# A change to a kernel

A Trainium2 kernel in raw Bass. Each change is traced through the code before it is run; then its result is given, and at the end why.

## The inputs

From the reference program:

~~~python
kernel_name = 'mk_adaln_d1_jaxref_r4_151434'
_drawn_inputs = setup_inputs
def setup_inputs(seed: int=0):
    np.random.seed(seed)
    _w = jnp.asarray
    def _L0_attn_setup():
        import jax, jax.numpy as jnp
        import numpy as np
        import math
        B, S, DIM, HEADS = (2, 512, 256, 16)
        def _alibi_slopes(n_heads):
            def pow2_slopes(n):
                start = 2 ** (-2 ** (-(math.log2(n) - 3)))
                return [start * start ** i for i in range(n)]
            if math.log2(n_heads).is_integer():
                slopes = pow2_slopes(n_heads)
            else:
                closest = 2 ** math.floor(math.log2(n_heads))
                slopes = pow2_slopes(closest)
                slopes += pow2_slopes(2 * closest)[0::2][:n_heads - closest]
            return np.asarray(slopes, dtype=np.float32).reshape(n_heads, 1, 1)
        key = jax.random.key(seed)
        k1, k2, k3 = jax.random.split(key, 3)
        x = jax.random.normal(k1, (B, S, DIM), dtype=jnp.float32)
        W_qkv = jax.random.normal(k2, (3 * DIM, DIM), dtype=jnp.float32) * 0.02
        W_o = jax.random.normal(k3, (DIM, DIM), dtype=jnp.float32) * 0.02
        return {'x': x, 'W_qkv': W_qkv, 'W_o': W_o}
    _L0_attn_in = _L0_attn_setup()
    def _L0_ffn_setup():
        import jax, jax.numpy as jnp
        import numpy as np
        D_MODEL = 256
        D_HIDDEN = 1024
        N_EXPERTS = 8
        B, S = (2, 512)
        key = jax.random.key(seed)
        ks = jax.random.split(key, 4)
        sd = 1.0 / np.sqrt(D_MODEL)
        sh = 1.0 / np.sqrt(D_HIDDEN)
        return {'x': jax.random.normal(ks[0], (B, S, D_MODEL), dtype=jnp.float32), 'Wg': jax.random.normal(ks[1], (D_MODEL, N_EXPERTS), dtype=jnp.float32) * sd, 'bg': jnp.zeros((N_EXPERTS,), dtype=jnp.float32), 'W1': jax.random.normal(ks[2], (N_EXPERTS, D_MODEL, D_HIDDEN), dtype=jnp.float32) * sd, 'b1': jnp.zeros((N_EXPERTS, D_HIDDEN), dtype=jnp.float32), 'W2': jax.random.normal(ks[3], (N_EXPERTS, D_HIDDEN, D_MODEL), dtype=jnp.float32) * sh, 'b2': jnp.zeros((N_EXPERTS, D_MODEL), dtype=jnp.float32)}
    _L0_ffn_in = _L0_ffn_setup()
    _L0_c = _w((lambda *s: np.random.randn(*s).astype(np.float32) * 0.05)(2, 256))
    _L0_wmod = _w((lambda *s: np.random.randn(*s).astype(np.float32) * 0.05)(256, 6 * 256) * 256 ** (-0.5))
    _d = {'L0_attn_x': _L0_attn_in['x'], 'L0_attn_W_qkv': _L0_attn_in['W_qkv'], 'L0_attn_W_o': _L0_attn_in['W_o'], 'L0_ffn_Wg': _L0_ffn_in['Wg'], 'L0_ffn_bg': _L0_ffn_in['bg'], 'L0_ffn_W1': _L0_ffn_in['W1'], 'L0_ffn_b1': _L0_ffn_in['b1'], 'L0_ffn_W2': _L0_ffn_in['W2'], 'L0_ffn_b2': _L0_ffn_in['b2'], 'L0_c': _L0_c, 'L0_wmod': _L0_wmod}
    _x0 = _d['L0_attn_x']
    _d['L0_attn_x'] = jax.random.normal(jax.random.fold_in(jax.random.key(seed), 1), (2, 2048, 256), dtype=_x0.dtype)
    del _x0
    return _d
def setup_inputs(seed=0):
    import zlib
    import numpy as np
    out = dict(_drawn_inputs(seed))
    spreads = {'L0_ffn_bg': (0.0, 0.1), 'L0_ffn_b1': (0.0, 0.465), 'L0_ffn_b2': (0.0, 0.321)}
    factors = {'L0_attn_W_qkv': 3.097, 'L0_attn_W_o': 3.676}
    for name, (base, spread) in spreads.items():
        noise = np.random.default_rng([zlib.crc32(name.encode()), seed]).standard_normal(out[name].shape)
        drawn = base * np.exp(spread * noise) if base else spread * noise
        out[name] = jnp.asarray(drawn.astype(out[name].dtype))
    for name, factor in factors.items():
        out[name] = (out[name] * factor).astype(out[name].dtype)
    return out
~~~

## The kernel

This version passes the check below. Parts that the changes do not touch are left out, as marked.

~~~python
import concourse.bass as bass
from concourse import mybir
from contextlib import ExitStack
import numpy as np
fp32 = mybir.dt.float32
bf16 = mybir.dt.bfloat16
i32 = mybir.dt.int32
ALU = mybir.AluOpType
ACT = mybir.ActivationFunctionType
AX = mybir.AxisListType
P = 128
B, S, D, H = 2, 2048, 256, 16
HD = D // H
KC = D // P
NTOK = B * S
CH = 512
TPC = CH // P
NCH = NTOK // CH
CPB = S // CH
NT = NTOK // P
G = 4
NG = H // G
HW = 32
NIT = B * NG
E, F = 8, 1024
# ... lines 26 to 31 stand in the diff
NU = NCH * NF
NPARTS = 5
# ... lines 34 to 37 left out
R_MAX = R_POS + 3
R_ALL = R_MAX + 3
PIECE = 1024
LAG = 0.55
SLACK = 0.02
ROWS_AFTER, NORM_AFTER = 6, 6
# ... lines 44 to 51 stand in the diff
    out = []
    for c in range(CPB):
        for t in range(TPC):
            n = (c * TPC + t + 1) * P
            whole, rest = divmod(n, PIECE)
# ... lines 57 to 64 left out
def products(k):
    c, t, j0, nh, i, k0, k1, last = PIECES[k]
    return [(j, (j - j0) * seat(k1 - k0) - k0, a, min(a + CH, k1), last and min(a + CH, k1) == k1)
            for j in range(j0, j0 + nh) for a in range(k0, k1, CH)]
PIECES = max_pieces()
NP = len(PIECES)
# ... lines 71 to 83 left out
def round_order():
    hop = 190
    first = before_lag()
    ones = [(k // NP, k % NP, i) for k in range(first, first + NP) for i in range(len(products(k % NP)))]
# ... lines 88 to 96 left out
    exps, reads, sums = [0.0, 0.0], [0.0, 0.0], [0.0, 0.0]
    step_end = [0.0] * (NS + 1)
    for _ in range(2):
# ... lines 100 to 141 left out
    core = [("part" if i < len(products(k)) - 1 else "max", 0, k, i)[:4 if i < len(products(k)) - 1 else 3]
            for k in range(before_lag()) for i in range(len(products(k)))]
# ... lines 144 to 172 left out
def open_stage(nc, ctx):
    def sb(name, shape, dt=fp32):
        return ctx.enter_context(nc.sbuf_tensor(name, shape, dt))
    def pb(name, shape, dt=fp32):
        return ctx.enter_context(nc.psum_tensor(name, shape, dt))
    def sem(name):
        return ctx.enter_context(nc.semaphore(name))
    return sb, pb, sem
def load_round(sp, g, r, u, first=0, end=LOADS):
# ... lines 182 to 191 left out
def stage_qkv(nc, g):
    with ExitStack() as ctx:
        sb, pb, sem = open_stage(nc, ctx)
        NQ, NREST = 4, 3
# ... lines 196 to 200 left out
        shift = sb("shift", [P, KC, B])
        gain = sb("gain", [P, KC, B])
        mod, sgn, mag = sb("modr", [B, 4, D]), sb("sgn", [B, 2, D]), sb("mag", [B, 2, D])
# ... lines 204 to 213 left out
        hT = sb("hT", [P, 2, KC, CH])
        rest = sb("rest", [P, NREST, CH])
        ps_t = pb("ps_t", [P, KC, CH])
# ... lines 217 to 227 left out
        dve, normed, turned, moded = sem("dve_chain1"), sem("normed"), sem("turned"), sem("moded")
# ... lines 229 to 235 left out
        with nc.Block() as block:
# ... lines 237 to 300 left out
                def link(ins):
                    link.n += 1
                    ins.then_inc(dve, 1)
                    v.wait_ge(dve, link.n)
# ... lines 305 to 408 left out
            def _(gp):
                def link(ins):
                    link.n += 1
                    ins.then_inc(split, 1)
                    gp.wait_ge(split, link.n)
                link.n = 0
                for i in range(2):
                    nc.gpsimd.memset(vp[:, i, :, :, HD:HW], 0.0).then_inc(vp_set, 1)
                gp.wait_ge(vp_set, 2)
                for i in range(2):
                    nc.gpsimd.memset(vp[:, i, :, :, HD:HD + 1], 1.0).then_inc(vp_set, 1)
                link(nc.gpsimd.memset(one[:], 1.0))
                for src, left, pieces, ready in ((al, alr, alp, al_in), (bb, bbr, bbp, bb_in)):
                    gp.wait_ge(ready, 16 if src is al else 32)
                    link(nc.gpsimd.tensor_copy(pieces[:, 0, :], src[:]))
                    link(nc.gpsimd.tensor_tensor(left[:], src[:], pieces[:, 0, :], ALU.subtract))
                    link(nc.gpsimd.tensor_copy(pieces[:, 1, :], left[:]))
                    link(nc.gpsimd.tensor_tensor(left[:], left[:], pieces[:, 1, :], ALU.subtract))
                    link(nc.gpsimd.tensor_copy(pieces[:, 2, :], left[:]))
                for u in range(NU):
                    gp.wait_ge(part2, u + 1)
                    nc.gpsimd.tensor_tensor(parts[:, u % NPARTS, 2, :], rest[:, u % NREST, :],
                                            parts[:, u % NPARTS, 1, :], ALU.subtract).then_inc(part3, 1)
            @block.tensor
            def _(pe):
# ... lines 434 to 458 left out
                for n in range(NCH):
                    pe.wait_ge(moded, n + 1)
                    for f in range(NF):
# ... lines 462 to 464 left out
                        for k in range(KC):
                            last = nc.tensor.matmul(ps_q[:, u % NQ, :], wqkv[:, k, f * P:(f + 1) * P],
                                                    hT[:, n % 2, k, :], start=(k == 0), stop=(k == KC - 1))
                        last.then_inc(qk_done, 1)
# ... lines 469 to 472 left out
                    for w in range(2):
# ... lines 474 to 476 left out
                        for i in range(2):
                            t = 2 * w + i
                            for k in range(KC):
                                last = nc.tensor.matmul(ps_v[:, u % 2, i, :], hT[:, n % 2, k, t * P:(t + 1) * P],
                                                        wqkv[:, k, 2 * D:3 * D], start=(k == 0), stop=(k == KC - 1))
                        last.then_inc(v_done, 1)
def stage_attention(nc, g):
    with ExitStack() as ctx:
        sb, pb, sem = open_stage(nc, ctx)
        kh, qh, vh, loaded = g.kh, g.qh, g.vh, g.loaded
        pr = sb("pr", [P, 2, G, CH])
        part = sb("part", [P, 2, 2, TPC, G])
# ... lines 489 to 495 stand in the diff
        on = sb("on", [P, 2, TPC, G * HD])
        ps_s = pb("ps_s", [P, 2, PIECE])
        ps_w = pb("ps_w", [P, 2, CH])
        ps_o = pb("ps_o", [P, CH])
        ps_m = pb("ps_m", [P, TPC, P])
        none_set, mx_done = sem("none_set"), sem("mx_done")
        filler_set, filler_out = sem("filler_set"), sem("filler_out")
# ... lines 503 to 508 left out
        before, turn, tail0, tail1 = plan()
        psm_b = ps_m[0:G * 3, 0:TPC // 2, :].rearrange("p t q -> p (t q)").bitcast(bf16)
        sums = ps_m[:].rearrange("p t (j c) -> p t j c", j=G)
        def over(eng, do):
# ... lines 513 to 519 left out
        with nc.Block() as block:
            @block.sync
            def _(sp):
# ... lines 523 to 545 left out
                for i in range(2):
                    sp.wait_ge(g.v_out[i], 32 * NCH)
                sp.dma_start(g.mod[:], g.mod_rows.unsqueeze(0).to_broadcast([P, B, 4, D])).then_inc(g.mix_in, 16)
                sp.dma_start(g.wo_in[:], g.woT.rearrange("(k p) n -> p k n", p=P)).then_inc(g.mix_in, 16)
                sp.dma_start(g.wg_s[:], g.wg.rearrange("(k p) e -> p k e", p=P)).then_inc(g.mix_in, 16)
# ... lines 551 to 562 stand in the diff
                    c, t = PIECES[k][:2]
                    j, at, a, z, diag = products(k)[i]
                    count = r * NP + k
                    if k == 0 and i == 0:
                        pe.wait_ge(loaded[ru], (n + (u + dr) // 2 + 1) * 16 * LOADS)
                    if i == 0 and (not isinstance(count, int) or count >= 2):
                        pe.wait_ge(s_read, count - 1)
                    q0 = (c * TPC + t) * P
                    mm = nc.tensor.matmul(ps_s[:, k % 2, at + a:at + z], qh[0:R_MAX, ru, j, q0:q0 + P],
                                          kh[0:R_MAX, ru, j, a:z], start=True, stop=not diag)
                    if diag:
                        mm = nc.tensor.matmul(ps_s[:, k % 2, at + z - P:at + z], g.ident_b[:], g.mask_q[:],
                                              start=False, stop=True)
                    if i == len(products(k)) - 1:
                        mm.then_inc(s_ready, 1)
                def scores(r, ru, s, i):
# ... lines 579 to 585 left out
                    for j in heads:
                        at = (j - heads[0]) * w
                        mm = nc.tensor.matmul(ps_w[:, bank, at:at + w], kh[0:R_ALL, ru, j, kb * P:(kb + 1) * P],
                                              qh[0:R_ALL, ru, j, c * CH + col:(c + 1) * CH],
                                              start=True, stop=not diag)
                        if diag:
                            mm = nc.tensor.matmul(ps_w[:, bank, at:at + P], g.ident_b[:], g.mask_k[:],
# ... lines 593 to 646 left out
            def _(act):
                def weights(r, s, i):
                    col = step_cols(*STEPS[s])
                    w = CH - col
                    heads = step_units(s)[i]
                    j, h = heads[0], len(heads)
                    if i == 0:
                        act.wait_ge(pv_done, r * NS + s + 1)
                    act.wait_ge(w_ready, r * UNITS[NS] + UNITS[s] + i + 1)
                    nc.scalar.activation(pr[:, s % 2, j:j + h, col:CH],
                                         ps_w[:, (UNITS[s] + i) % 2, 0:h * w].rearrange("p (h q) -> p h q", h=h),
                                         ACT.Exp).then_inc(p_ready, 1)
                def do(items, n, u, first):
                    for kind, dr, *a in items:
                        r = n * 2 + u + dr
                        if kind == "unit":
                            weights(r, *a)
                        elif kind == "rows":
                            q = r * CPB + a[0]
                            act.wait_ge(m_turned, q + 1)
                            if not isinstance(q, int) or q >= 1:
                                act.wait_ge(m_in, q * 16 * G)
                            nc.scalar.copy(mrow[:], psm_b).then_inc(m_copied, 1)
                        elif kind == "take":
                            c, = a
                            q = r * CPB + c
                            act.wait_ge(pv_done, r * NS + STEPS.index((c, TPC * (c + 1) - 1)) + 3)
                            act.wait_ge(o_turned, q + 1)
                            nc.scalar.copy(osb[:], ps_o[:]).then_inc(o_copied, 1)
                act.sem_inc(p_ready, 2)
                over(act, do)
            @block.vector
            def _(v):
                def do(items, n, u, first):
                    for kind, dr, *a in items:
# ... lines 682 to 699 left out
                        elif kind == "norm":
# ... lines 701 to 703 left out
                            nc.vector.reciprocal(rsum[:], sums[:, :, :, HD]).then_inc(r_done, 1)
                            v.wait_ge(r_done, q + 1)
                            v.wait_ge(o_out[c % 2], (r * (CPB // 2) + c // 2) * 16 + 1)
                            nc.vector.tensor_tensor(on[:, c % 2, :, :].rearrange("p t (j d) -> p t j d", j=G),
                                                    sums[:, :, :, 0:HD],
                                                    rsum[:].unsqueeze(3).to_broadcast([P, TPC, G, HD]),
                                                    ALU.mult).then_inc(on_ready, 1)
# ... lines 711 to 713 left out
            def _(gp):
                def do(items, n, u, first):
                    for kind, dr, *a in items:
                        if kind != "rows":
                            continue
                        q = (n * 2 + u + dr) * CPB + a[0]
                        done = 0
                        gp.wait_ge(mx_done, q + 1)
                        if not isinstance(q, int) or q >= 1:
                            gp.wait_ge(m_turned, q)
                        for i in range(3):
                            nc.gpsimd.tensor_tensor(ms[:, :, :, i], mx[:], none[:], ALU.add).then_inc(pool, 1)
                            done += 1
                            if i < 2:
                                gp.wait_ge(pool, q * MOPS + done)
                                nc.gpsimd.tensor_tensor(mx[:], mx[:], ms[:, :, :, i], ALU.subtract
                                                        ).then_inc(pool, 1)
                                done += 1
# ... lines 732 to 739 stand in the diff
    with ExitStack() as ctx:
# ... lines 741 to 747 stand in the diff
        aT = sb("aT", [P, 2, KC, P])
# ... lines 749 to 751 left out
        sd, rs = sb("sd3", [P, RING]), sb("rs3", [P, RING])
        hT = sb("hT3", [P, 2, KC, P])
        ps_i = pb("ps_i", [P, 2, CH])
# ... lines 755 to 771 stand in the diff
            @block.sync
            def _(sp):
# ... lines 774 to 803 left out
                for i in range(NX):
                    sp.wait_ge(x1_out[i], 16 * len(range(i, NCH, NX)))
            @block.tensor
            def _(pe):
                def turn_in(u):
# ... lines 809 to 813 left out
                    for k in range(KC):
                        mm = nc.tensor.transpose(ps_i[:, u % 2, k * P:(k + 1) * P],
                                                 at[:, n % NAT, t, k * P:(k + 1) * P], g.const[:, C_ID:C_ID + P])
                    mm.then_inc(i_turned, 1)
                def mix(u):
                    pe.wait_ge(i_copied, u + 1)
# ... lines 820 to 826 stand in the diff
                    pe.wait_ge(h_ready, u + 1)
                    if u >= 2:
                        pe.wait_ge(h_copied, u - 1)
                    for k in range(KC):
                        mm = nc.tensor.transpose(ps_t[:, u % 2, k * P:(k + 1) * P],
                                                 g.h2[:, u, k * P:(k + 1) * P], g.const[:, C_ID:C_ID + P])
                    mm.then_inc(turned, 1)
                def gate(u):
# ... lines 835 to 848 stand in the diff
                        mix(u - MIX)
                    if 0 <= u - TURN < NT:
# ... lines 851 to 856 stand in the diff
                    if u < NT:
                        act.wait_ge(i_turned, u + 1)
                        if u >= 2:
                            act.wait_ge(a_done, u - 1)
                        nc.scalar.copy(aT[:, u % 2, :, :], ps_i[:, u % 2, 0:D].rearrange("p (k t) -> p k t", k=KC)
                                       ).then_inc(i_copied, 1)
                    w = u - NORM
                    if 0 <= w < NT:
                        act.wait_ge(mv_ready, w + 1)
                        if w >= RING:
                            act.wait_ge(rs_ready, w - RING + 1)
                        nc.scalar.activation(sd[:, w % RING:w % RING + 1], mv[:, w % RING, 1:2], ACT.Sqrt,
                                             bias=eps[:, 0:1]).then_inc(sd_ready, 1)
                    w = u - TURN
                    if 0 <= w < NT:
                        act.wait_ge(turned, w + 1)
                        if w >= 2:
                            act.wait_ge(l_done, w - 1)
                        nc.scalar.copy(hT[:, w % 2, :, :], ps_t[:, w % 2, 0:D].rearrange("p (k t) -> p k t", k=KC)
# ... lines 876 to 889 stand in the diff
                            v.wait_ge(x_in[n % NX], 16 * (n // NX + 1))
                        v.wait_ge(a_done, u + 1)
                        nc.vector.tensor_tensor(x1[:, n % NX, t, :], ps_a[:, u % 2, 0:D], x1[:, n % NX, t, :], ALU.add
# ... lines 893 to 901 left out
                    if 0 <= w < NT:
                        v.wait_ge(sd_ready, w + 1)
                        if w >= RING:
# ... lines 905 to 915 stand in the diff
                        v.wait_ge(mv_ready, w + 1)
                        if w >= RING:
                            v.wait_ge(h_ready, w - RING + 1)
                        nc.vector.scalar_tensor_tensor(g.h2[:, w, 0:D], x1[:, n % NX, t, :],
                                                       mv[:, w % RING, 0:1], g.mod[:, w // (NT // B), 2, :],
                                                       ALU.subtract, ALU.mult).then_inc(scaled, 1)
                    w = u - 2
                    if 0 <= w < NT:
                        v.wait_ge(rs_ready, w + 1)
                        v.wait_ge(scaled, w + 1)
# ... lines 926 to 961 stand in the diff
                    link.n += 1
# ... lines 963 to 987 stand in the diff
                link(nc.vector.tensor_copy(cum[:, 0, :], tiles[:]))
                j, d = 0, 1
                while d < E:
# ... lines 991 to 1025 stand in the diff
        b1s = sb("b1s", [3, E, F], bf16)
        b2s = sb("b2s", [3, E, D], bf16)
        one3 = sb("one3", [3, P], bf16)
        ht = sb("ht", [P, 2, ROW])
# ... lines 1030 to 1033 left out
        gate = sb("gate", [P, 2, D])
        xg = sb("xg", [P, 2, D])
        held = sb("held", [P, 2])
        hT = sb("hT5", [P, 2, KC, P])
# ... lines 1038 to 1045 left out
        h_in = [sem(f"h_in{i}") for i in range(2)]
# ... lines 1047 to 1052 left out
        numbered, prepared, y_ready, xg_set = sem("numbered5"), sem("prepared"), sem("y_ready5"), sem("xg_set")
        def tiles(eng, body):
# ... lines 1055 to 1062 left out
        with nc.Block() as block:
            @block.sync
# ... lines 1065 to 1075 stand in the diff
            @block.gpsimd
            def _(gp):
                def hold(earlier):
                    if reached(earlier, 1):
                        gp.wait_ge(holds, earlier)
                    nc.gpsimd.tensor_tensor(held[:, 1:2], held[:, 0:1], held[:, 0:1], ALU.add).then_inc(holds, 1)
                def body(i, u, half_i):
                    if reached(i, 1):
                        scatter(i - 1, 1 - u)
                    gp.wait_ge(prepared, i + 1)
                    hold(i * 2)
                    nc.gpsimd.indirect_dma_start(
                        out=xg[:, u, :], out_offset=None, in_=g.x1_rows,
                        in_offset=bass.IndirectOffsetOnAxis(ap=index[:, u:u + 1], axis=0),
                        bounds_check=last, oob_is_err=False).then_inc(xg_in[u], 16)
                def scatter(i, u):
                    gp.wait_ge(y_ready, i + 1)
                    hold(i * 2 + 1)
                    nc.gpsimd.indirect_dma_start(
                        out=g.out.rearrange("b s d -> (b s) d"),
                        out_offset=bass.IndirectOffsetOnAxis(ap=index[:, u:u + 1], axis=0),
                        in_=ys[:, u, :], in_offset=None,
                        bounds_check=last, oob_is_err=False).then_inc(y_out[u], 16)
                last = gp.to_reg(NTOK - 1)
# ... lines 1100 to 1102 left out
                gp.wait_ge(xg_set, 2)
                tiles(gp, body)
                scatter(SLOTS - 1, 0)
                gp.wait_ge(y_out[0], 16 * (SLOTS // 2 + 1))
                gp.wait_ge(y_out[1], 16 * (SLOTS // 2))
            @block.tensor
            def _(pe):
# ... lines 1110 to 1167 left out
            def _(act):
                def body(i, u, half_i):
                    for half in range(2):
                        act.wait_ge(f_done, i * 2 + half + 1)
                        nc.scalar.activation(ge[:, u, half * CH:(half + 1) * CH], ps_1[:, half, :], ACT.Gelu
                                             ).then_inc(g_done, 1)
                tiles(act, body)
            @block.vector
            def _(v):
# ... lines 1177 to 1181 left out
                def prepare(i, u, half_i):
# ... lines 1183 to 1192 left out
                    nc.vector.scalar_tensor_tensor(gate[:, u, :], g.mod[:, 1, 3, :], batch[:, 1:2], gate0[:],
                                                   ALU.mult, ALU.add).then_inc(prepared, 1)
                def output(i, u, half_i):
                    v.wait_ge(y_done, i + 1)
                    v.wait_ge(prepared, i + 1)
                    nc.vector.tensor_tensor(ys[:, u, :], ps_y[:, 0:D], gate[:, u, :], ALU.mult).then_inc(y_copied, 1)
                    v.wait_ge(y_copied, i + 2)
                    v.wait_ge(xg_in[u], half_i * 16 + 16)
                    nc.vector.tensor_tensor(ys[:, u, :], ys[:, u, :], xg[:, u, :], ALU.add).then_inc(y_ready, 1)
# ... lines 1202 to 1215 left out
def build(nc, g, stages=(1, 2, 3, 4, 5)):
    def dram(name, shape, dt):
        return nc.dram_tensor(name, shape, dt, kind="Internal").ap()
    g.qk_rows = dram("qk_rows", (NIT, 2, 3, G * HD, S), bf16)
    g.v_rows = dram("v_rows", (NIT, S, P), fp32)
    g.pos_rows = dram("pos_rows", (NIT, 3, G * S), bf16)
    g.one_rows = dram("one_rows", (3, G * S), bf16)
    g.mod_rows = dram("mod_rows", (B, 4, D), fp32)
    g.att_rows = dram("att_rows", (NIT, P, S // P, G * HD), fp32)
# ... lines 1225 to 1231 stand in the diff
        g.ident_b = sb("ident_b", [P, P], bf16)
        g.mask_q = sb("mask_q", [P, P], bf16)
        g.mask_k = sb("mask_k", [P, P], bf16)
        g.mod = sb("mod", [P, B, 4, D])
# ... lines 1236 to 1244 stand in the diff
        g.mix_in, g.w1_in, g.w2_in, g.ones_in = sem("mix_in"), sem("w1_in"), sem("w2_in"), sem("ones_in")
        g.loaded = [sem(f"loaded{i}") for i in range(2)]
        g.w1 = [sb("w1_0", [P, E, F])]
        with ExitStack() as rounds:
            def buffer(name, shape, dt):
                return rounds.enter_context(nc.sbuf_tensor(name, shape, dt))
# ... lines 1251 to 1259 left out
        with ExitStack() as mid:
            g.h2 = mid.enter_context(nc.sbuf_tensor("h2", [P, NT, ROW], fp32))
# ... lines 1262 to 1264 left out
def constants():
# ... lines 1266 to 1268 left out
    c[:, C_MQ:C_MQ + P] = np.where(j > i, -1e30, 0.0)
    c[:, C_MK:C_MK + P] = np.where(j < i, -1e30, 0.0)
    c[:, C_TRI:C_TRI + P] = i < j
# ... lines 1272 to 1278 stand in the diff
    return c, alibi.astype(np.float32)
def laid_out(inputs):
    a = {k: np.ascontiguousarray(np.asarray(v)) for k, v in inputs.items()}
    const, alibi = constants()
# ... lines 1283 to 1304 left out
~~~

## The check

Each version is built for the chip and then run in the instruction-level simulator with its race detector on. The run must end, and the outputs must be finite and agree with the reference within bounds. A version can fail by a data race, a semaphore race, a deadlock, NaN or inf, wrong values, a read of memory that it has not written, or a refusal by the build. The simulator fills memory that was never written with NaN and refuses most reads of bytes that still belong to an earlier tile.

## Change 1, to the kernel above

~~~diff
--- before.py
+++ after.py
@@ -26,6 +26,8 @@
 FC = F // P
 SLOTS = NT + E - 1
 ROW = D + 1
+REGION = NTOK + P
+FILL = E * REGION
 EPS = 1e-5
 SCALE = HD ** -0.5
 NF = 4
@@ -44,8 +46,9 @@
 CUT = 4
 C_ID, C_MQ, C_MK, C_TRI, C_SMALL = 0, P, 2 * P, 3 * P, 4 * P
 C_RANK, C_THR, C_TOKEN = C_SMALL, C_SMALL + E, C_SMALL + E + NT
-C_TILE = C_TOKEN + NT
-C_END = C_TILE + SLOTS + 1
+C_REGION = C_TOKEN + NT
+C_TILE = C_REGION + E
+C_END = C_TILE + SLOTS + 2
 class Tensors:
     pass
 def max_pieces():
@@ -489,7 +492,6 @@
         mx = sb("mx", [P, TPC, G])
         ms = sb("ms", [P, TPC, G, 3], bf16)
         none = sb("none", [P, TPC, G])
-        filler = sb("filler", [P, ROW])
         mrow = sb("mrow", [G * 3, CH], bf16)
         osb = sb("osb", [P, CH])
         rsum = sb("rsum", [P, TPC, G])
@@ -551,12 +553,11 @@
                 sp.dma_start(g.bg_s[:], g.bg.unsqueeze(0).to_broadcast([P, E])).then_inc(g.mix_in, 16)
                 sp.dma_start(g.w1[0][:], g.w1_dram[:, 0:P, :].rearrange("e p n -> p e n")).then_inc(g.w1_in, 16)
                 sp.wait_ge(filler_set, 2)
-                for i in range(SLOTS + 2):
-                    sp.dma_start(g.sorted_h[i * P:(i + 1) * P, :], filler[:]).then_inc(filler_out, 16)
+                sp.dma_start(g.sorted_h[FILL:FILL + P, :], g.filler[:]).then_inc(filler_out, 16)
                 over(sp, do)
                 for i in range(2):
                     sp.wait_ge(o_out[i], 16 * NIT * CPB // 2 + 1)
-                sp.wait_ge(filler_out, 16 * (SLOTS + 2))
+                sp.wait_ge(filler_out, 16)
             @block.tensor
             def _(pe):
                 def maxima(n, u, r, ru, dr, k, i):
@@ -732,8 +733,8 @@
                                 gp.wait_ge(pool, q * MOPS + done)
                 gp.sem_inc(pv_done, 2)
                 nc.gpsimd.memset(none[:], 0.0).then_inc(none_set, 1)
-                nc.gpsimd.memset(filler[:, 0:D], 0.0).then_inc(filler_set, 1)
-                nc.gpsimd.memset(filler[:, D:ROW], float(NTOK)).then_inc(filler_set, 1)
+                nc.gpsimd.memset(g.filler[:, 0:D], 0.0).then_inc(filler_set, 1)
+                nc.gpsimd.memset(g.filler[:, D:ROW], float(NTOK)).then_inc(filler_set, 1)
                 gp.wait_ge(none_set, 1)
                 over(gp, do)
 def stage_mix(nc, g):
@@ -741,7 +742,7 @@
         sb, pb, sem = open_stage(nc, ctx)
         RING = 4
         NAT, NX = 3, 3
-        wo = sb("wo", [P, B, KC, D])
+        wo = [sb("wo0", [P, KC, D]), g.wo_in]
         wo_in, wg, bg = g.wo_in, g.wg_s, g.bg_s
         eps = sb("eps3", [P, 1])
         at = sb("at", [P, NAT, TPC, D])
@@ -755,17 +756,27 @@
         ps_a = pb("ps_a", [P, 2, CH])
         ps_t = pb("ps_t3", [P, 2, CH])
         ps_l = pb("ps_l", [P, 2, CH])
+        before, ones = sb("before", [P, P], bf16), sb("ones3", [P, P], bf16)
+        logits, hot, key, slot = (sb(n, [P, TPC, E]) for n in ("logits", "hot", "key", "slot"))
+        hot_b = sb("hot_b", [P, TPC, E], bf16)
+        top, slot_f = sb("top", [P, TPC]), sb("slot_f", [P, TPC])
+        counts = [ps_l[:, i, TPC * E:2 * TPC * E].rearrange("p (t e) -> p t e", e=E) for i in range(2)]
+        totals = [ps_l[:, i, 2 * TPC * E:(2 * TPC + 1) * E] for i in range(2)]
+        routed, hot_done, counted, slots_done, scattered = (
+            sem("routed"), sem("hot_done"), sem("counted"), sem("slots_done"), sem("scattered"))
         at_in = [sem(f"at_in{i}") for i in range(NAT)]
         x_in = [sem(f"x_in3{i}") for i in range(NX)]
         wo_ready, i_turned, i_copied, a_done, x1_ready = (
             sem("wo_ready"), sem("i_turned"), sem("i_copied"), sem("a_done"), sem("x1_ready"))
         st_ready, mv_ready, sd_ready, rs_ready, scaled, h_ready = (
             sem("st_ready"), sem("mv_ready"), sem("sd_ready"), sem("rs_ready"), sem("scaled"), sem("h_ready"))
-        turned, h_copied, l_done, l_read = sem("turned3"), sem("h_copied"), sem("l_done"), sem("l_read")
+        turned, h_copied, l_done = sem("turned3"), sem("h_copied"), sem("l_done")
         x1_out = [sem(f"x1_out{i}") for i in range(NX)]
         x_v = g.x.rearrange("b (n t p) d -> (b n) p t d", p=P, t=TPC)
         x1_v = g.x1_rows.rearrange("(n t p) d -> n p t d", p=P, t=TPC)
-        MIX, SUM, NORM, TURN, GATE = 1, 1, 2, 5, 6
+        MIX, NORM, TURN, GATE = 1, 2, 5, 6
+        ROUTED = 10
+        COUNT = TPC + GATE + 4
         def at_tile(u):
             return u // TPC, u % TPC
         with nc.Block() as block:
@@ -820,7 +831,7 @@
                     if u >= 2:
                         pe.wait_ge(x1_ready, u - 1)
                     for k in range(KC):
-                        mm = nc.tensor.matmul(ps_a[:, u % 2, 0:D], aT[:, u % 2, k, :], wo[:, u // (NT // B), k, :],
+                        mm = nc.tensor.matmul(ps_a[:, u % 2, 0:D], aT[:, u % 2, k, :], wo[u // (NT // B)][:, k, :],
                                               start=(k == 0), stop=(k == KC - 1))
                     mm.then_inc(a_done, 1)
                 def turn(u):
@@ -835,14 +846,26 @@
                     n, t = at_tile(u)
                     pe.wait_ge(h_copied, u + 1)
                     if t == 0 and n >= 2:
-                        pe.wait_ge(l_read, n - 1)
+                        pe.wait_ge(routed, (n - 2) * ROUTED + 1)
                     for k in range(KC):
                         mm = nc.tensor.matmul(ps_l[:, n % 2, t * E:(t + 1) * E], hT[:, u % 2, k, :], wg[:, k, :],
                                               start=(k == 0), stop=(k == KC - 1))
                     mm.then_inc(l_done, 1)
+                def count(n):
+                    pe.wait_ge(hot_done, n + 1)
+                    if n >= 2:
+                        pe.wait_ge(routed, (n - 1) * ROUTED)
+                    nc.tensor.matmul(counts[n % 2], before[:], hot_b[:], start=True, stop=False)
+                    for t in range(1, TPC):
+                        nc.tensor.matmul(counts[n % 2][:, t:, :], ones[:], hot_b[:, 0:TPC - t, :],
+                                         start=False, stop=(t == TPC - 1))
+                    for t in range(TPC):
+                        mm = nc.tensor.matmul(totals[n % 2], ones[:], hot_b[:, t, :],
+                                              start=(t == 0), stop=(t == TPC - 1))
+                    mm.then_inc(counted, 1)
                 pe.wait_ge(g.mix_in, 16 * 4)
                 pe.wait_ge(wo_ready, 1)
-                for u in range(NT + GATE):
+                for u in range(NT - TPC + COUNT + 1):
                     if u < NT:
                         turn_in(u)
                     if 0 <= u - MIX < NT:
@@ -851,6 +874,8 @@
                         turn(u - TURN)
                     if 0 <= u - GATE < NT:
                         gate(u - GATE)
+                    if u >= COUNT and (u - COUNT) % TPC == 0:
+                        count((u - COUNT) // TPC)
             @block.scalar
             def _(act):
                 for u in range(NT + TURN):
@@ -876,14 +901,62 @@
                                        ).then_inc(h_copied, 1)
             @block.vector
             def _(v):
+                def route(u, place):
+                    n, k = divmod((u - TPC - GATE - 1) * 4 + place, 4 * TPC)
+                    if not 0 <= n < NCH or k > 11:
+                        return
+                    if k == 0 and n:
+                        v.wait_ge(slots_done, n)
+                    if n or k:
+                        v.wait_ge(routed, n * ROUTED + (k if k < 7 else min(k - 1, ROUTED - 1)))
+                    rank = g.const[:, C_RANK:C_RANK + E].unsqueeze(1).to_broadcast([P, TPC, E])
+                    if k == 0:
+                        v.wait_ge(l_done, TPC * (n + 1))
+                        last = nc.vector.tensor_tensor(logits[:],
+                                                       ps_l[:, n % 2, 0:TPC * E].rearrange("p (t e) -> p t e", e=E),
+                                                       bg[:].unsqueeze(1).to_broadcast([P, TPC, E]), ALU.add)
+                    elif k == 1:
+                        last = nc.vector.tensor_reduce(top[:], logits[:], AX.X, ALU.max)
+                    elif k == 2:
+                        last = nc.vector.tensor_tensor(hot[:], logits[:],
+                                                       top[:].unsqueeze(2).to_broadcast([P, TPC, E]), ALU.is_equal)
+                    elif k == 3:
+                        last = nc.vector.tensor_tensor(key[:], hot[:], rank, ALU.mult)
+                    elif k == 4:
+                        last = nc.vector.tensor_reduce(top[:], key[:], AX.X, ALU.max)
+                    elif k == 5:
+                        last = nc.vector.tensor_tensor(hot[:], rank,
+                                                       top[:].unsqueeze(2).to_broadcast([P, TPC, E]), ALU.is_equal)
+                    elif k == 6:
+                        if n:
+                            v.wait_ge(counted, n)
+                        nc.vector.tensor_copy(hot_b[:], hot[:]).then_inc(hot_done, 1)
+                    elif k == 7:
+                        v.wait_ge(counted, n + 1)
+                        last = nc.vector.tensor_tensor(slot[:], counts[n % 2],
+                                                       g.ends[:].unsqueeze(1).to_broadcast([P, TPC, E]), ALU.add)
+                    elif k == 8:
+                        last = nc.vector.tensor_tensor(key[:], slot[:], hot[:], ALU.mult)
+                    elif k == 9:
+                        last = nc.vector.tensor_reduce(slot_f[:], key[:], AX.X, ALU.add)
+                    elif k == 10:
+                        nc.vector.tensor_copy(g.slots[:, n * TPC:(n + 1) * TPC], slot_f[:]).then_inc(slots_done, 1)
+                    else:
+                        last = nc.vector.tensor_tensor(g.ends[:], g.ends[:], totals[n % 2], ALU.add)
+                    if k not in (6, 10):
+                        last.then_inc(routed, 1)
                 v.wait_ge(g.mix_in, 16 * 4)
                 nc.vector.memset(eps[:], EPS)
+                nc.vector.memset(ones[:], 1.0)
+                nc.vector.tensor_copy(before[:], g.const[:, C_TRI:C_TRI + P])
+                nc.vector.tensor_copy(g.ends[:], g.const[:, C_REGION:C_REGION + E])
                 nc.vector.tensor_copy(g.h2[:, :, D], g.const[:, C_TOKEN:C_TOKEN + NT]).then_inc(g.numbered, 1)
                 for b in range(B):
                     for k in range(KC):
-                        last = nc.vector.tensor_tensor(wo[:, b, k, :], wo_in[:, k, :], g.mod[:, b, 0, :], ALU.mult)
+                        last = nc.vector.tensor_tensor(wo[b][:, k, :], wo_in[:, k, :], g.mod[:, b, 0, :], ALU.mult)
                 last.then_inc(wo_ready, 1)
-                for u in range(NT + GATE + 2):
+                for u in range(NT + TPC + GATE + 1):
+                    route(u, 0)
                     if u < NT:
                         n, t = at_tile(u)
                         if t == 0:
@@ -905,11 +978,13 @@
                             v.wait_ge(h_ready, w - RING + 1)
                         nc.vector.reciprocal(rs[:, w % RING:w % RING + 1], sd[:, w % RING:w % RING + 1]
                                              ).then_inc(rs_ready, 1)
+                    route(u, 1)
                     if u < NT:
                         v.wait_ge(x1_ready, u + 1)
                         if u >= RING:
                             v.wait_ge(mv_ready, u - RING + 1)
                         nc.vector.bn_stats(st[:, u % RING, :], x1[:, n % NX, t, :]).then_inc(st_ready, 1)
+                    route(u, 2)
                     w = u - 1
                     if 0 <= w < NT:
                         n, t = at_tile(w)
@@ -926,36 +1001,42 @@
                         nc.vector.scalar_tensor_tensor(g.h2[:, w, 0:D], g.h2[:, w, 0:D], rs[:, w % RING:w % RING + 1],
                                                        g.mod[:, w // (NT // B), 1, :], ALU.mult, ALU.add
                                                        ).then_inc(h_ready, 1)
-                    n = (u - GATE - 1) // TPC - 1
-                    if (u - GATE - 1) % TPC == 0 and n >= 0:
-                        v.wait_ge(l_done, TPC * (n + 1))
-                        nc.vector.tensor_tensor(g.logits[:, n * TPC:(n + 1) * TPC, :],
-                                                ps_l[:, n % 2, 0:TPC * E].rearrange("p (t e) -> p t e", e=E),
-                                                bg[:].unsqueeze(1).to_broadcast([P, TPC, E]), ALU.add
-                                                ).then_inc(l_read, 1)
+                    route(u, 3)
+            @block.gpsimd
+            def _(gp):
+                gp.wait_ge(g.numbered, 1)
+                for n in range(NCH):
+                    gp.wait_ge(slots_done, n + 1)
+                    gp.wait_ge(h_ready, TPC * (n + 1))
+                    for t in range(n * TPC, (n + 1) * TPC):
+                        nc.gpsimd.indirect_dma_start(
+                            out=g.sorted_h, out_offset=bass.IndirectOffsetOnAxis(ap=g.slots[:, t:t + 1], axis=0),
+                            in_=g.h2[:, t, :], in_offset=None).then_inc(scattered, 16)
+                gp.wait_ge(scattered, 16 * NT)
 def stage_route(nc, g):
     with ExitStack() as ctx:
         sb, pb, sem = open_stage(nc, ctx)
-        top = sb("top", [P, NT])
-        key = sb("key", [P, NT, E])
-        hot = sb("hot", [P, NT, E])
-        ones = sb("ones4", [P, P])
-        run = sb("run", [P, 2, NT, E])
-        tot = sb("tot", [P, NT, E])
+        NS2 = SLOTS + 2
+        amount = sb("amount", [P, E])
         over = sb("over", [P, E, NT])
         tiles = sb("tiles", [P, E])
         cum = sb("cum", [P, 2, E])
-        base = sb("base", [P, E])
-        slot = sb("slot", [P, NT, E])
-        slot_f = sb("slot_f", [P, NT])
-        of_tile = sb("of_tile", [P, SLOTS + 1, E])
-        exp_f = sb("exp_f", [P, SLOTS + 1])
-        ps_p = pb("ps_p", [P, NT, E])
-        ps_n = pb("ps_n", [P, NT, E])
-        dve, hot_done, sums, slots_done, scattered = (
-            sem("dve4"), sem("hot_done"), sem("sums4"), sem("slots_done"), sem("scattered"))
-        rank = g.const[:, C_RANK:C_RANK + E]
+        first = sb("first", [P, E])
+        shift = sb("shift4", [P, E])
+        past, come, inside, row = (sb(n, [P, NS2, E]) for n in ("past", "come", "inside", "row"))
+        exp_f, some, row_f = (sb(n, [P, NS2]) for n in ("exp_f", "some", "row_f"))
+        tails = sb("tails", [P, E], i32)
+        dve, tails_set, tails_out = sem("dve4"), sem("tails_set"), sem("tails_out")
+        region = g.const[:, C_REGION:C_REGION + E]
+        tile = g.const[:, C_TILE:C_END]
         with nc.Block() as block:
+            @block.sync
+            def _(sp):
+                sp.wait_ge(tails_set, 1)
+                for e in range(E):
+                    r = sp.value_load(tails[0:1, e:e + 1], min_val=e * REGION, max_val=e * REGION + NTOK)
+                    sp.dma_start(g.sorted_h[bass.ds(r, P), :], g.filler[:]).then_inc(tails_out, 16)
+                sp.wait_ge(tails_out, 16 * E)
             @block.vector
             def _(v):
                 def link(ins):
@@ -963,25 +1044,9 @@
                     ins.then_inc(dve, 1)
                     v.wait_ge(dve, link.n)
                 link.n = 0
-                rank_b = rank.unsqueeze(1).to_broadcast([P, NT, E])
-                nc.vector.memset(ones[:], 1.0)
-                link(nc.vector.tensor_reduce(top[:], g.logits[:], AX.X, ALU.max))
-                link(nc.vector.tensor_tensor(hot[:], g.logits[:], top[:].unsqueeze(2).to_broadcast([P, NT, E]),
-                                             ALU.is_equal))
-                link(nc.vector.tensor_tensor(key[:], hot[:], rank_b, ALU.mult))
-                link(nc.vector.tensor_reduce(top[:], key[:], AX.X, ALU.max))
-                nc.vector.tensor_tensor(hot[:], rank_b, top[:].unsqueeze(2).to_broadcast([P, NT, E]),
-                                        ALU.is_equal).then_inc(hot_done, 1)
-                v.wait_ge(sums, 1)
-                nc.vector.tensor_copy(run[:, 0, :, :], ps_n[:])
-                link(nc.vector.tensor_copy(tot[:], ps_n[:]))
-                i, d = 0, 1
-                while d < NT:
-                    nc.vector.tensor_copy(run[:, 1 - i, 0:d, :], run[:, i, 0:d, :])
-                    link(nc.vector.tensor_tensor(run[:, 1 - i, d:NT, :], run[:, i, d:NT, :], run[:, i, 0:NT - d, :],
-                                                 ALU.add))
-                    i, d = 1 - i, 2 * d
-                link(nc.vector.tensor_tensor(over[:], run[:, i, NT - 1, :].unsqueeze(2).to_broadcast([P, E, NT]),
+                nc.vector.tensor_copy(tails[:], g.ends[:]).then_inc(tails_set, 1)
+                link(nc.vector.tensor_tensor(amount[:], g.ends[:], region, ALU.subtract))
+                link(nc.vector.tensor_tensor(over[:], amount[:].unsqueeze(2).to_broadcast([P, E, NT]),
                                              g.const[:, C_THR:C_THR + NT].unsqueeze(1).to_broadcast([P, E, NT]),
                                              ALU.is_gt))
                 link(nc.vector.tensor_reduce(tiles[:], over[:], AX.X, ALU.add))
@@ -991,35 +1056,23 @@
                     nc.vector.tensor_copy(cum[:, 1 - j, 0:d], cum[:, j, 0:d])
                     link(nc.vector.tensor_tensor(cum[:, 1 - j, d:E], cum[:, j, d:E], cum[:, j, 0:E - d], ALU.add))
                     j, d = 1 - j, 2 * d
-                link(nc.vector.tensor_tensor(base[:], cum[:, j, :], tiles[:], ALU.subtract))
-                link(nc.vector.tensor_scalar(base[:], base[:], float(P), None, ALU.mult))
-                link(nc.vector.tensor_tensor(slot[:], run[:, i, :, :], tot[:], ALU.subtract))
-                link(nc.vector.tensor_tensor(slot[:], ps_p[:], slot[:], ALU.add))
-                link(nc.vector.tensor_tensor(slot[:], slot[:], base[:].unsqueeze(1).to_broadcast([P, NT, E]), ALU.add))
-                link(nc.vector.tensor_tensor(slot[:], slot[:], hot[:], ALU.mult))
-                link(nc.vector.tensor_reduce(slot_f[:], slot[:], AX.X, ALU.add))
-                nc.vector.tensor_copy(g.slots[:], slot_f[:]).then_inc(slots_done, 1)
-                link(nc.vector.tensor_tensor(of_tile[:], cum[:, j, :].unsqueeze(1).to_broadcast([P, SLOTS + 1, E]),
-                                             g.const[:, C_TILE:C_END].unsqueeze(2).to_broadcast([P, SLOTS + 1, E]),
+                link(nc.vector.tensor_tensor(first[:], cum[:, j, :], tiles[:], ALU.subtract))
+                link(nc.vector.scalar_tensor_tensor(shift[:], first[:], -float(P), region, ALU.mult, ALU.add))
+                tile_b = tile.unsqueeze(2).to_broadcast([P, NS2, E])
+                nc.vector.tensor_tensor(past[:], cum[:, j, :].unsqueeze(1).to_broadcast([P, NS2, E]), tile_b, ALU.is_le)
+                link(nc.vector.tensor_tensor(come[:], first[:].unsqueeze(1).to_broadcast([P, NS2, E]), tile_b,
                                              ALU.is_le))
-                link(nc.vector.tensor_reduce(exp_f[:], of_tile[:], AX.X, ALU.add))
-                link(nc.vector.tensor_scalar(g.expert[:], exp_f[:], float(E - 1), None, ALU.min))
-            @block.tensor
-            def _(pe):
-                pe.wait_ge(hot_done, 1)
-                nc.tensor.matmul(ps_p[:].rearrange("p t e -> p (t e)"), g.const[:, C_TRI:C_TRI + P],
-                                 hot[:].rearrange("p t e -> p (t e)"), start=True, stop=True)
-                nc.tensor.matmul(ps_n[:].rearrange("p t e -> p (t e)"), ones[:],
-                                 hot[:].rearrange("p t e -> p (t e)"), start=True, stop=True).then_inc(sums, 1)
-            @block.gpsimd
-            def _(gp):
-                gp.wait_ge(slots_done, 1)
-                gp.wait_ge(g.numbered, 1)
-                for t in range(NT):
-                    nc.gpsimd.indirect_dma_start(
-                        out=g.sorted_h, out_offset=bass.IndirectOffsetOnAxis(ap=g.slots[:, t:t + 1], axis=0),
-                        in_=g.h2[:, t, :], in_offset=None).then_inc(scattered, 16)
-                gp.wait_ge(scattered, 16 * NT)
+                link(nc.vector.tensor_reduce(exp_f[:], past[:], AX.X, ALU.add))
+                nc.vector.tensor_scalar(g.expert[:], exp_f[:], float(E - 1), None, ALU.min)
+                link(nc.vector.tensor_tensor(inside[:], come[:], past[:], ALU.subtract))
+                link(nc.vector.tensor_tensor(row[:], inside[:], shift[:].unsqueeze(1).to_broadcast([P, NS2, E]),
+                                             ALU.mult))
+                nc.vector.tensor_reduce(some[:], inside[:], AX.X, ALU.add)
+                link(nc.vector.tensor_reduce(row_f[:], row[:], AX.X, ALU.add))
+                link(nc.vector.tensor_scalar(exp_f[:], tile, float(P), -float(FILL), ALU.mult, ALU.add))
+                link(nc.vector.tensor_tensor(some[:], some[:], exp_f[:], ALU.mult))
+                link(nc.vector.tensor_tensor(some[:], some[:], row_f[:], ALU.add))
+                nc.vector.tensor_scalar(g.start[:], some[:], float(FILL), None, ALU.add)
 def stage_experts(nc, g):
     with ExitStack() as ctx:
         sb, pb, sem = open_stage(nc, ctx)
@@ -1065,11 +1118,14 @@
             def _(sp):
                 sp.dma_start(b1s[:], g.b1_rows.rearrange("s (e n) -> s e n", e=E)).then_inc(w_in, 16)
                 sp.dma_start(b2s[:], g.b2_rows.rearrange("s (e n) -> s e n", e=E)).then_inc(w_in, 16)
+                def load(i, u):
+                    r = sp.value_load(g.start[0:1, bass.ds(i, 1)], min_val=0, max_val=FILL)
+                    sp.dma_start(ht[:, u, :], g.sorted_h[bass.ds(r, P), :]).then_inc(h_in[u], 16)
                 def body(i, u, half_i):
                     sp.wait_ge(x_copied, i + 1)
-                    sp.dma_start(ht[:, u, :], g.sorted_h[bass.ds((i + 2) * P, P), :]).then_inc(h_in[u], 16)
+                    load(i + 2, u)
                 for i in range(2):
-                    sp.dma_start(ht[:, i, :], g.sorted_h[i * P:(i + 1) * P, :]).then_inc(h_in[i], 16)
+                    load(i, i)
                 tiles(sp, body)
                 sp.wait_ge(h_in[0], 16 * (SLOTS // 2 + 2))
                 sp.wait_ge(h_in[1], 16 * (SLOTS // 2 + 1))
@@ -1225,7 +1281,7 @@
     g.b1_rows = dram("b1_rows", (3, E * F), bf16)
     g.b2_rows = dram("b2_rows", (3, E * D), bf16)
     g.x1_rows = dram("x1_rows", (NTOK, D), fp32)
-    g.sorted_h = dram("sorted_h", ((SLOTS + 2) * P, ROW), fp32)
+    g.sorted_h = dram("sorted_h", (FILL + P, ROW), fp32)
     with ExitStack() as ctx:
         sb, pb, sem = open_stage(nc, ctx)
         g.const = sb("const", [P, C_END])
@@ -1236,9 +1292,11 @@
         g.wo_in = sb("wo_in", [P, KC, D])
         g.wg_s = sb("wg_s", [P, KC, E])
         g.bg_s = sb("bg_s", [P, E])
-        g.logits = sb("logits", [P, NT, E])
+        g.filler = sb("filler", [P, ROW])
+        g.ends = sb("ends", [P, E])
         g.slots = sb("slots", [P, NT], i32)
-        g.expert = sb("expert", [P, SLOTS + 1], i32)
+        g.expert = sb("expert", [P, SLOTS + 2], i32)
+        g.start = sb("start", [P, SLOTS + 2], i32)
         g.numbered = sem("numbered")
         g.parts_out = [sem(f"parts_out{i}") for i in range(NPARTS)]
         g.v_out = [sem(f"v_out{i}") for i in range(2)]
@@ -1272,7 +1330,8 @@
     c[:, C_RANK:C_RANK + E] = E - np.arange(E)
     c[:, C_THR:C_THR + NT] = P * np.arange(NT)
     c[:, C_TOKEN:C_TOKEN + NT] = P * np.arange(NT) + i
-    c[:, C_TILE:C_END] = np.arange(SLOTS + 1)
+    c[:, C_REGION:C_REGION + E] = REGION * np.arange(E)
+    c[:, C_TILE:C_END] = np.arange(SLOTS + 2)
     start = 2.0 ** (-2.0 ** -(np.log2(H) - 3))
     slopes = np.array([start * start ** i for i in range(H)], np.float32)
     alibi = -slopes[:, None] * np.arange(S, dtype=np.float32)[None, :]
~~~

### Trace

1. The diff in order.
 - Constants: REGION = 4096+128 = 4224, FILL = 8*4224 = 33792; C_REGION is added, and the tile constant widens to SLOTS+2 = 41.
 - Attention: `filler` becomes `g.filler`; one fill DMA replaces 41.
 - Mix: `wo` becomes `[wo0, g.wo_in]`. Routing tiles, `counts`/`totals` views of `ps_l`, and semaphores `routed`, `hot_done`, `counted`, `slots_done`, `scattered` are added; `l_read` goes. PE gains `count`, DVE gains `route`, and GpSimd scatters per chunk.
 - Route: the slot computation is replaced by `tails`, `g.expert`, `g.start`.
 - Experts: tile loads start at `g.start`.
 - Build: `sorted_h` has 33920 rows; `g.logits` goes; `g.ends`, `g.start`, `g.filler` come.

2. Filler. GpSimd sets `g.filler` with two increments, sync waits `filler_set, 2`, writes rows 33792..33919, and ends on `filler_out, 16`. One DMA gives 16. The later tail DMAs read the same global tensor, so its bytes are owned and written.

3. Does the in-place `wo_in` lose data? For b=0, `wo0[k] = wo_in[k]*mod0` for k=0,1; for b=1, `wo_in[k]` is overwritten by itself times mod1. For the values, the b=0 reads come first in program order, and PE waits `wo_ready, 1` from the last write. Tiles 0..15 use wo0 and 16..31 use wo_in, which is right.

4. `route` counts. k=0..5, 7, 8, 9, 11 increment `routed`: ten, equal to ROUTED. Waits: k=6 and k=7 ask n*10+6; k=8, 7; k=9, 8; k=10 and k=11, 9. Each asks for its producer and no more. k=0 of chunk n asks n*10 and `slots_done` n. `hot_b` is rewritten after `counted, n`, so the previous count has read it.

5. Trips. DVE reaches k=0 of chunk n at u = 11+4n, k=7 at u = 12+4n place 3, and k=11 at u = 13+4n place 3. Chunk 7 ends at u = 41; the loop runs to 42. PE counts chunk n at u = 14+4n; chunk 7 at 42, its last trip.

6. Does DVE, stopped at u = 12+4n on `counted`, starve PE on its way to 14+4n? `mix(13+4n)` asks `x1_ready` 12+4n, produced by trip 11+4n. `turn(9+4n)` asks `h_ready` 10+4n, produced in trip 11+4n. `gate(8+4n)` asks `h_copied` 9+4n, from ACT trip 13+4n. That trip first takes the square root of tile 11+4n, whose statistics DVE makes in trip 12+4n before place 3. `hot_done` n+1 is raised at place 2 of that trip. The gate's `routed` n*10+1 came at trip 11+4n. Every printed wait is met, so no cycle appears.

7. Accumulation bits in `ps_l`. `count` first writes all 32 columns with start=True, adds for t=1..3, then opens `totals`. The Trainium skill on PSUM says a start clears the bank's written bits and leaves data; the counts group is already finished, and PE writes land in issue order. At u = 14+4n the gate of chunk n+2, t=0, finishes its two matmuls before `count`. No sum is lost. The triangle gives earlier partitions and the shifted products earlier tiles, so the values are right.

8. Are the `ps_l` readers kept away from PE writes in the same bank? Logits (columns 0..31), counts (32..63) and totals (64..71) share bank n%2. The old `l_read` guarded the only read.
 - k=0: `gate` for chunk n+2 waits `routed` n*10+1, so it is ordered.
 - k=7: `gate(9+4n)`, t=1 of chunk n+2, needs `h_copied` 10+4n. For n=0..4, ACT raises that in trip 14+4n after its square root of tile 12+4n, which needs `mv_ready` 13+4n from DVE trip 13+4n. That trip's place 0 waited for k=7, so for n=0..4 it is ordered.
 - k=11: DVE reads `totals[n % 2]` at place 3 of trip 13+4n, after the `mv_ready` that frees ACT. The next `mix(14+4n)` asks `x1_ready` 13+4n and `turn(10+4n)` asks `h_ready` 11+4n, both already made in trip 12+4n. Nothing printed makes `gate(9+4n)` wait for the tenth `routed` of chunk n.

9. Can that last pair meet? Take n=0: after `mv_ready` 13, DVE runs two 256-column `scalar_tensor_tensor` instructions, then reads bank 0. ACT meanwhile runs a one-column square root and a 256-column copy, after which PE writes tile 9's logits at columns 8..15 of bank 0. The two paths are of similar length, so either may come first or they may overlap. The bytes differ, but the Trainium skill on PSUM says TensorE writing and VectorE reading one bank and quadrant together is a collision even at disjoint columns. This recurs for n=0..5; chunks 6 and 7 have no later gate. All 128 partitions take part, so quadrants do not separate them.

10. Scatter. GpSimd waits `slots_done` n+1, `h_ready` 4(n+1) and `numbered`; the 32 DMAs are awaited with 16*32. Each slot is region start plus rank, at most 7*4224+4095, inside `sorted_h`.

11. Tails. `tails` is copied from `g.ends` before `tails_set`; each DMA covers 128 rows from at most e*4224+4096, ending at the region's end. The eight ranges are disjoint and are awaited with 128. The dynamic range of each load fits.

12. `g.start`. For a tile of expert e: inside is 1, giving region − 128*first + 128*tile. Otherwise `some` is 0 and the result is 33792. All values are exact in fp32. A partial tile ends within 128 rows of the region's fill, so it reads tails. Index i+2 reaches 40 of 41 entries.

13. Are the last, unlinked writes of `g.start` and `g.expert` complete before stage 5? They sit at the end of a Block. The earlier version's last logits write was likewise followed only by a Block end before its next reader, also on DVE, which suggests a drain there; the Block's own code is not printed, so this stays a small risk.

14. New operands: DVE instructions read at most one PSUM tensor, GpSimd touches none, the matmuls pair bf16 with bf16, and PSUM outputs are fp32. SBUF growth is small and two large tiles shrink.

15. Weighing. Values, counts and addresses hold. A gap is the bank shared by the `totals` read at k=11 and the next gate writes, left unordered once `l_read` became an early `routed` count. Whether it is met depends on schedule, or on whether the detector judges by bank, so passing remains well possible. The forecast is a PSUM bank conflict in the mix stage.

Verdict before the run: it fails with a data race (chance of passing: 45 in 100).

### Result

The version failed with a data race.

~~~text
PsumBankConflict: PSUM bank conflict (core 0): PE WRITE(ps_l) and the earlier DVE READ(ps_l) both use PSUM bank 6, partitions 0-31, and nothing orders them: the earlier instruction is DVE instruction #996 and engine PE is only synchronized with DVE instructions through #989.
Prior Instruction I-11036 : DVE TensorTensor wait:S[routed]>=9 out=[dt.float32@ends_set:[[8, 128], [1, 8]]] in=[dt.float32@ends_set:[[8, 128], [1, 8]], dt.float32@ps_l_set+64:[[1024, 128], [1, 8]]] op=AluOpType.add  update:S[routed]++1
Current Instruction I-10155 :  PE Matmult wait:S[h_copied]>=10 out=[dt.float32@ps_l_set+8:[[1024, 128], [1, 8]]] in=[dt.float32@wg_s_set:[[16, 128], [1, 8]], dt.float32@hT3_set+256:[[512, 128], [1, 128]]] start_tensor_calc=True stop_tensor_calc=False tile_size=(128, 128) tile_position=(0, 0) 
~~~

## Trying a fix

Steps 8 and 9 found it for n=0: DVE #996 (`routed`>=9, `ps_l_set+64`) is the k=11 `totals` read; PE at `ps_l_set+8` after `h_copied`>=10 is `gate(9)`, synchronized only through #989. The t=1 gate must wait for the tenth `routed`; at t=0 that would precede `count(n)` and deadlock.

~~~diff
--- before.py
+++ after.py
@@ -848,4 +848,6 @@
                     if t == 0 and n >= 2:
                         pe.wait_ge(routed, (n - 2) * ROUTED + 1)
+                    if t == 1 and n >= 2:
+                        pe.wait_ge(routed, (n - 1) * ROUTED)
                     for k in range(KC):
                         mm = nc.tensor.matmul(ps_l[:, n % 2, t * E:(t + 1) * E], hT[:, u % 2, k, :], wg[:, k, :],
~~~

Gate t=1 of chunk n+2, in PE trip 15+4n, now follows every DVE read of chunk n in the shared bank; t=2 and t=3 follow in queue order. The awaited k=11, in DVE trip 13+4n, needs `count(n)` and `mix(13+4n)`, both in PE trip 14+4n, so no printed cycle appears. The `routed` increments are chained on DVE. The remaining risk is a fault hidden so far in the later chunks, the tails or the dynamic tile loads. Chance of passing: 85 in 100.

The patched version passed the check.

The run confirms that the one wait removes the conflict and that no deadlock follows; the patched version was not run on a chip. The patch cures the fault, with order on the first gate that needs it. It gives up the overlap of that gate with the totals read and with the DVE instructions queued just ahead of that read. `count`'s own `pe.wait_ge(routed, (n - 1) * ROUTED)` now repeats what the t=1 gate of its chunk has already waited for.

## Why change 1 failed

The deciding rule is the Trainium skill's page on PSUM, which the message applies: TensorE writing and VectorE reading one bank and quadrant at once collide, even at disjoint columns. By that page an overlap on the chip raises an error and can give the read wrong data; this was not run.

Before the change `l_read` followed the bank's sole read, so one wait at t == 0 sufficed.

The trace in hindsight. Step 8 decided it: it followed `h_copied` back to `mv_ready` 13+4n and found nothing tying `gate(9+4n)` to the tenth `routed`. Step 9's range n=0..5 holds on a recount, since chunk n+2 must not exceed 7.

Step 9's "similar length" of the two paths is an untimed guess; the report rests on missing order, not on timing. It also names only the two `scalar_tensor_tensor` instructions, though the `reciprocal` into `rs`, `bn_stats` and the `route` steps k=9 and k=10 likely stand between `mv_ready` and the read as well. The line that raises `mv_ready` is left out, but those six instructions fit the gap from #989 to #996 in the report.

Step 4's "Each asks for its producer and no more" is false for k=11. It asks for the ninth `routed` of its chunk, from k=9, which produces none of its operands; the last earlier reader of `g.ends` is k=7, the seventh. The stricter wait does no harm.

Step 13 leaned on the Block's unprinted end. The patched version leaves the last writes of `g.start` and `g.expert` as they were and passes, so the check raised nothing against them; the Block's own code stays unseen.

To carry over. When a change adds a later read to a PSUM bank, check that every PE write into the same bank and quadrants is ordered either before or after that read, even if the columns differ. Here the t=0 gate is ordered before it, through `count` and `counted`, and only the gates from t=1 on needed a wait that counts the last read.
